# A change to a kernel

A Trainium2 kernel in raw Bass. Each change is traced through the code before it is run; then its result is given, and at the end why.

## The inputs

From the reference program:

~~~python
kernel_name = 'mk_audio_tower_d1_tok_audfeat1024_r4_4cb25a'
~~~

The reference program's inputs, by name, type and shape:

~~~text
x: float32 [32, 375, 256]
L0_tok_Wv: float32 [256, 256]
L0_tok_bv: float32 [256]
L0_tok_Wo: float32 [256, 256]
L0_tok_bo: float32 [256]
L0_tok_decay_w: float32 [32]
L0_attn_wq: float32 [256, 256]
L0_attn_bq: float32 [256]
L0_attn_wk: float32 [256, 256]
L0_attn_bk: float32 [256]
L0_attn_wv: float32 [256, 256]
L0_attn_bv: float32 [256]
L0_attn_wo: float32 [256, 256]
L0_attn_bo: float32 [256]
L0_ffn_router_w: float32 [256, 16]
L0_ffn_wg_r: float32 [16, 256, 64]
L0_ffn_wu_r: float32 [16, 256, 64]
L0_ffn_wd_r: float32 [16, 64, 256]
L0_ffn_wg_s: float32 [2, 256, 128]
L0_ffn_wu_s: float32 [2, 256, 128]
L0_ffn_wd_s: float32 [2, 128, 256]
~~~

## The kernel

This version passes the check below. Parts that the changes do not touch are left out, as marked.

~~~python
from contextlib import ExitStack
import concourse.bass as bass
from concourse import mybir
F32 = mybir.dt.float32
F32R = mybir.dt.float32r
BF16 = mybir.dt.bfloat16
I32 = mybir.dt.int32
U32 = mybir.dt.uint32
ALU = mybir.AluOpType
ACT = mybir.ActivationFunctionType
AX = mybir.AxisListType
P = 128
# ... lines 13 to 15 left out
class Shapes:
    def __init__(self, x, decay_w, wg_r, wg_s):
        self.B, self.S_in, self.D = x.shape
# ... lines 19 to 29 left out
        self.PAGE = P
        pages = (2 * self.B * self.S + self.E * (self.PAGE - 1)) // self.PAGE
        self.PAGES = pages + -pages % 4
        self.ROW_TILES = self.B * self.S // P
        assert self.ROW_TILES * P == self.B * self.S and self.PAGES <= 2 * P
# ... lines 35 to 39 left out
class SharedWeights:
    def __init__(self, sh, sb, sem, router_w, wg_s, wu_s, wd_s):
        self.sh = sh
# ... lines 43 to 49 left out
    def load(self, eng):
        for k in range(2):
            for dst, src in ((self.gate, self.wg_s), (self.up, self.wu_s)):
                eng.dma_start(dst[:, k, :, :], src.rearrange("n (k p) m -> k p n m", k=2)[k])\
# ... lines 54 to 56 left out
def attention_phase(nc, sem, sh, front, experts, h2_dram, x_sorted, y_sorted, pages_cleared,
                    x, tok_Wv, tok_bv, tok_Wo, tok_bo, decay_w, wq, bq, wk, bk, wv, bv, wo, bo):
    S, D, NT, T, B = sh.S, sh.D, sh.NT, sh.T, sh.B
# ... lines 60 to 64 left out
    ROWS = 3 * sh.HD
    with ExitStack() as ctx:
        def sb(name, shape, dt=F32):
            return ctx.enter_context(nc.sbuf_tensor(name, shape, dt))
        bank = [ctx.enter_context(nc.psum_tensor(f"bank{i}", [P, BANK], F32)) for i in range(8)]
        bank_max, bank_exp = bank[0:2], bank[2:4]
        bank_pv = bank[4:6]
        bank_dense = bank[6:8]
        ident = sb("ident", [P, P])
        own_row = sb("own_row", [P, 2, P], BF16)
        causal = sb("causal", [P, 2, 4, P], BF16)
# ... lines 76 to 82 stand in the diff
        w_v = [sb(f"w_v_{s}", [P, 2, D], F32R) for s in ("hi", "lo")]
        w_o = sb("w_o", [P, 2, D])
        bias_mix = sb("bias_mix", [P, D])
        bias_v = sb("bias_v", [P, D])
        bias_o = sb("bias_o", [P, D])
        bias_q = sb("bias_q", [P, 2])
        bias_k = sb("bias_k", [P, 2])
        x_in = [sb(f"x_in{p}", [P, NT, D]) for p in range(2)]
        q_flat, k_flat, mixed, *nT = front
# ... lines 92 to 101 left out
        q_rows = [sb(f"q_rows{p}", [P, 8, S], F32R) for p in range(2)]
        k_rows = [sb(f"k_rows{p}", [P, 8, S], F32R) for p in range(2)]
# ... lines 104 to 116 left out
        rows_loaded = [[sem(f"rows_loaded{p}_{h}") for h in range(2)] for p in range(2)]
        max_loaded = [[sem(f"max_loaded{p}_{h}") for h in range(2)] for p in range(2)]
# ... lines 119 to 144 left out
        raw = {n: flat0[:, 512 * i:512 * (i + 1)].rearrange("p (k d) -> p k d", k=2)
               for i, n in enumerate(("wq", "wk", "wv", "tv", "to"))}
        perm = {n: flat1[:, 512 * i:512 * (i + 1)].rearrange("p (k d) -> p k d", k=2)
                for i, n in enumerate(("wq", "wk"))}
# ... lines 149 to 156 left out
        bias_row = {n: resid[0][0:1, i, :] for i, n in enumerate(("wq", "wk"))}
        bias_perm = {n: out_rows[0][0:1, i, :] for i, n in enumerate(("wq", "wk"))}
# ... lines 159 to 164 left out
        with nc.Block() as block:
# ... lines 166 to 182 left out
            def _(eng):
# ... lines 184 to 206 left out
            def _(eng):
# ... lines 208 to 214 left out
                for c in range(2):
                    rows = slice(64 * c, 64 * c + 64)
                    eng.wait_ge(idents, 1 + 4 * c)
                    for h in range(2):
                        eng.affine_select(out=own_row[rows, h, :], in_=own_row[rows, h, :],
                                          compare_op=ALU.not_equal, fill=1.0, base=64 * h, pattern=[[-1, P]],
                                          channel_multiplier=1).then_inc(idents, 1)
                        eng.affine_select(out=causal[rows, h, :, :], in_=causal[rows, h, :, :],
# ... lines 223 to 226 left out
                eng.memset(zeros[:, :], 0.0)
                eng.memset(moments[:, :, :], 1.0)
                for p in range(2):
                    eng.memset(val[p][:, :, :, :], 1.0)
                    eng.memset(k_rows[p][:, :, :].bitcast(F32), 1.0)
                    eng.memset(q_rows[p][:, :, :].bitcast(F32), 0.0)
            @block.tensor
            def _(eng):
# ... lines 235 to 257 left out
            def _(eng):
# ... lines 259 to 283 left out
                for n, scale in (("wq", sh.HD ** -0.5), ("wk", 1.0)):
                    for e in range(2):
                        for h in range(2):
                            for k in range(2):
                                dst = perm[n][:, k, 128 * e + 64 * h:128 * e + 64 * h + 64]
# ... lines 289 to 291 left out
                            dst = bias_perm[n][:, 128 * e + 64 * h:128 * e + 64 * h + 64]
# ... lines 293 to 309 left out
        class Step:
# ... lines 311 to 322 left out
            def names(b):
                mix, front, maxima, attend, finish = (0 <= b + d < B for d in (3, 2, 1, 0, -1))
# ... lines 325 to 332 left out
            def product(self, name):
                k = self.dense[name]
                return k % 2, k + self.i * (2 * DENSE)
# ... lines 336 to 358 left out
        with nc.Block() as block:
            @block.tensor
            def _(eng):
# ... lines 362 to 368 left out
                def split_product(out, pairs):
                    terms = [(a[i], m[j]) for a, m in pairs for i, j in ((0, 0), (0, 1), (1, 0))]
                    for n, (a, m) in enumerate(terms):
# ... lines 372 to 374 left out
                def split_rows(bank_, out, pairs, first):
                    terms = [(a[i], m[j]) for a, m in pairs for i, j in ((0, 0), (0, 1), (1, 0))]
                    for n, (a, m) in enumerate(terms):
# ... lines 378 to 380 left out
                def conv(st, j):
                    if j == 0:
                        eng.wait_ge(x_loaded[(st.b + 1) % 2], st.turn(3, 32, 32))
                    ps = open_bank(st, f"conv{j}")
                    xs = x_in[(st.b + 1) % 2]
                    for t in range(NT):
                        n = min(BAND, S - t * P)
                        kk = sh.T_in[t]
                        last = eng.matmul(ps[:, t * P:t * P + n], xs[0:kk, t, j * P:(j + 1) * P],
                                          band[0:kk, 0:n], start=(t == 0), stop=(t == NT - 1),
                                          skip_group_check=True)
                    close(last)
                def by_token(st, name, tiles, lhs, rhs):
                    ps = open_bank(st, name)
                    for n, t in enumerate(tiles):
                        tok = slice(t * P, t * P + T[t])
# ... lines 397 to 400 left out
                def hid_rows(st, n):
                    if n == 0:
                        eng.wait_ge(dense_read, st.read_before("conv1"))
                    by_token(st, f"hid{n}", [(0, 1), (2,)][n], mixed, w_mix)
                def normed_T(st, j):
                    ps = open_bank(st, f"nT{j}")
                    if j == 0:
                        eng.wait_ge(normed_done, st.at(2, NT, NT))
                    for t in range(NT):
                        last = eng.transpose(ps[:, t * P:t * P + T[t]], normed[0:T[t], t, j * P:(j + 1) * P],
                                             ident[0:T[t], 0:T[t]])
                    close(last)
                def query_key(st, name, j, w):
                    ps = open_bank(st, f"{name}{j}")
                    if name == "q" and j == 0:
                        par, k = st.product("nT1")
                        eng.wait_ge(dense_read, k + 1)
                    src = nT[st.b % 2]
                    close(split_product(ps[:, 0:S], [([w[0][:, k, j * P:(j + 1) * P], w[1][:, k, j * P:(j + 1) * P]],
                                                      [src[0][:, k, :], src[1][:, k, :]]) for k in range(2)]))
                def values(st, n):
                    by_token(st, f"val{n}", [(0, 1), (2,)][n], nT[(st.b + 1) % 2], w_v)
                def out_rows_(st, n):
                    if n == 0:
                        eng.wait_ge(attn_done, st.at(-1, 2, 2))
                    ps = open_bank(st, f"out{n}")
                    for m, t in enumerate([(0, 1), (2,)][n]):
                        for k in range(2):
                            last = eng.matmul(ps[0:T[t], m * D:(m + 1) * D], attnT[:, k, t * P:t * P + T[t]],
                                              w_o[:, k, :], start=(m == 0 and k == 0), stop=(k == 1),
                                              skip_group_check=True)
                    close(last)
                def max_T(st, half, shift):
                    ps = open_bank(st, f"maxT{half}")
                    eng.wait_ge(max_taken, st.at(shift, GROUPS * UNITS, 2 * UNITS * (half + 1)))
                    for t in range(NT):
                        last = eng.transpose(ps[0:8, t * P:t * P + T[t]], neg_max[0:T[t], t, half, :],
                                             ident[0:T[t], 0:T[t]])
                    close(last)
                def open_max(st, g, u):
                    n = g * UNITS + u
                    if u == 0 and g % 2 == 0:
                        eng.wait_ge(rows_loaded[(st.b + 1) % 2][g // 2], st.turn(1, 224, 224))
                    if not (st.b + 1 == 0 and isinstance(st.i, int) and n < 2):
                        eng.wait_ge(max_taken, st.at(1, GROUPS * UNITS, n - 1))
                def scores_for_max(st, g, u, m):
                    ps = bank_max[(g * UNITS + u) % 2]
                    t, heads = MAX_UNITS[u]
                    q, k = q_rows[(st.b + 1) % 2], k_rows[(st.b + 1) % 2]
                    w = KEYS_OF[t]
                    rows, slot = slice(64 * (g % 2), 64 * (g % 2) + 64), 4 * (g // 2) + heads[m]
                    eng.matmul(ps[0:T[t], m * w:(m + 1) * w], q[rows, slot, t * P:t * P + T[t]],
                               k[rows, slot, 0:w], start=(m == 0), stop=False, skip_group_check=True)
                def hide_later_keys(g, u):
# ... lines 455 to 457 left out
                    rows = slice(64 * (g % 2), 64 * (g % 2) + 64)
                    for h in range(2):
                        part, first = min(64, d - 64 * h), 64 * h
                        dst = ps[0:d, 0:m * w].rearrange("q (m w) -> q m w", w=w)[:, :, t * P + first:t * P + d]
                        group = slice(rows.start, rows.start + part)
                        last = eng.matmul(dst, own_row[group, h, 0:d], causal[group, h, 0:m, first:d],
# ... lines 464 to 471 left out
                def scores_for_exp(st, g, u, m):
                    ps = bank_exp[(g * UNITS + u) % 2]
                    t, heads = EXP_UNITS[u]
                    q, k = q_rows[st.b % 2], k_rows[st.b % 2]
# ... lines 476 to 483 left out
                def scores(st, g, u):
                    if st.maxima:
                        open_max(st, g, u)
                    if st.attend:
                        open_exp(st, g, u)
                    for m in range(4):
                        if st.maxima and m < len(MAX_UNITS[u][1]):
                            scores_for_max(st, g, u, m)
                        if st.attend and m < len(EXP_UNITS[u][1]):
                            scores_for_exp(st, g, u, m)
                    if st.maxima:
# ... lines 495 to 508 left out
                                          probs[g % 2][0:kk, j, OFF[t]:OFF[t] + CUT[t]],
                                          start=(t == 0), stop=(t == NT - 1),
                                          tile_position=(0, 32 * j), skip_group_check=True)
                    if t == NT - 1:
                        last.then_inc(pv_done, 1)
                def step(st):
# ... lines 515 to 523 stand in the diff
                                    products_with_values(st, 3, -1, t)
                                if g > 0 and st.attend:
# ... lines 526 to 550 stand in the diff
            @block.scalar
            def _(eng):
                def take_hi(st, name, dst, rows=P, bias=None):
                    par, k = st.product(name)
                    eng.wait_ge(dense_done, k + 1)
                    src = bank_dense[par][0:rows, 0:S]
                    if bias is None:
                        ins = eng.activation(dst, src, ACT.Copy)
                    else:
                        ins = eng.activation(dst, src, ACT.Identity, bias=bias)
                    ins.then_inc(dense_hi, 1)
                def normalise(st):
                    eng.wait_ge(shift_done, st.at(2, 1, 1))
                    for t in range(NT):
                        eng.activation(normed[0:T[t], t, :], hid[st.b % 2][0:T[t], t, :], ACT.Identity,
                                       bias=shift_by[0:T[t], t:t + 1], scale=rstd[0:T[t], t:t + 1])\
                            .then_inc(normed_done, 1)
                def keep(st, g, shift):
                    half, e = g // 2, 1 - g % 2
                    if not (isinstance(st.i, int) and st.b + shift == 0 and half == 0):
                        eng.wait_ge(joined, st.at(shift, 2, half))
# ... lines 572 to 575 left out
                def exps(st, g, u):
                    n = g * UNITS + u
                    if u == 0 and not (isinstance(st.i, int) and st.b == 0 and g < 2):
                        eng.wait_ge(pv_done, st.at(0, GROUPS, g - 1))
                    eng.wait_ge(exp_scores, st.at(0, GROUPS * UNITS, n + 1))
                    t, heads = EXP_UNITS[u]
                    w = CUT[t]
                    first = heads[0]
# ... lines 584 to 627 stand in the diff
                HALF_1_AT, HALF_0_AT = (10, 11, 12, 13, 16), (22, 24, 25, 26, 27)
                HI = ["maxT1", "nT0", "nT1", "q0", "q1", "k0", "k1", "maxT0", "conv0", "conv1"]
                def take_lo(st, name, dst, hi, rows=P, bias=None):
                    par, k = st.product(name)
                    eng.wait_ge(dense_hi, st.hi_at + [m for m in HI if m in st.dense].index(name) + 1)
                    src = bank_dense[par][0:rows, 0:S]
                    if bias is None:
                        ins = eng.tensor_tensor(dst, src, hi.bitcast(F32), ALU.subtract)
                    else:
                        ins = eng.scalar_tensor_tensor(out=dst, in0=src, scalar=bias, in1=hi.bitcast(F32),
                                                       op0=ALU.add, op1=ALU.subtract)
                    ins.then_inc(dense_read, 1)
                def maxima(st, g, u):
# ... lines 641 to 647 left out
                    dst = neg_max[0:T[t], t, hf, first:first + len(heads)]
                    eng.tensor_reduce(dst, src, AX.X, ALU.max, negate=True).then_inc(max_taken, 1)
                def hid_out(st, n):
                    par, k = st.product(f"hid{n}")
# ... lines 652 to 654 left out
                    for m, t in enumerate([(0, 1), (2,)][n]):
# ... lines 656 to 658 left out
                def norm_stats(st):
                    _, k = st.product("hid1")
# ... lines 661 to 666 left out
                def values(st, n):
                    par, k = st.product(f"val{n}")
                    eng.wait_ge(dense_done, k + 1)
                    for m, t in enumerate([(0, 1), (2,)][n]):
                        dst = val[(st.b + 1) % 2][0:T[t], t, :, :].rearrange("k a (q f) -> k a q f", q=4)[:, :, 0::3, :]
                        src = bank_dense[par][0:T[t], m * D:(m + 1) * D].rearrange("k (a e f) -> k a e f", e=2, f=16)
                        b = bias_v[0:T[t], :].rearrange("k (a e f) -> k a e f", e=2, f=16)
                        last = eng.tensor_tensor(dst, src, b, ALU.add)
                    last.then_inc(dense_read, 1)
                def out_sum(st, n):
# ... lines 677 to 680 left out
                    par, k = st.product(f"out{n}")
                    eng.wait_ge(dense_done, k + 1)
                    for m, t in enumerate([(0, 1), (2,)][n]):
# ... lines 684 to 687 left out
                def gather_sums(st, half, shift, piece):
                    if piece == 0:
                        wait_alone(eng, joined, st.at(shift, 2, half + 1), passed_dve)
                        eng.stream_shuffle(sums[:, :], sums_swapped[:, :], [(i + 16) % 32 for i in range(32)])\
                            .then_inc(sums_ready, 1)
                    else:
                        if piece == 1:
                            eng.wait_ge(sums_ready, st.at(shift, 2, half + 1))
                        cols = slice((piece - 1) * (S // 4), piece * (S // 4))
                        eng.reciprocal(recip[:, cols], sums[:, cols]).then_inc(recip_done, 1)
                def step(st):
                    for n in range(GROUPS * UNITS):
                        g, u = divmod(n, UNITS)
                        if st.maxima:
                            maxima(st, g, u)
                        if st.front and n in (2, 3):
# ... lines 704 to 706 left out
                        if n == 6 and st.attend:
                            take_lo(st, "maxT1", maxT[1][0:8, 1, :], maxT[0][0:8, 1, :], 8)
                        if st.finish and n in HALF_1_AT:
                            gather_sums(st, 1, -1, HALF_1_AT.index(n))
                        if st.maxima and n in (7, 27):
                            values(st, (7, 27).index(n))
                        if st.front and n in (9, 10):
                            j = n - 9
                            take_lo(st, f"nT{j}", nT[st.b % 2][1][:, j, :], nT[st.b % 2][0][:, j, :])
                        if st.front and n in (14, 15):
                            j = n - 14
                            take_lo(st, f"q{j}", q_flat[1][:, j, :], q_flat[0][:, j, :], bias=bias_q[:, j:j + 1])
                        if st.front and n in (18, 19):
                            j = n - 18
                            take_lo(st, f"k{j}", k_flat[1][:, j, :], k_flat[0][:, j, :], bias=bias_k[:, j:j + 1])
                        if n == 21 and st.maxima:
                            take_lo(st, "maxT0", maxT[1][0:8, 0, :], maxT[0][0:8, 0, :], 8)
                        if st.attend and n in HALF_0_AT:
                            gather_sums(st, 0, 0, HALF_0_AT.index(n))
                        if st.finish and n in (23, 24):
                            out_sum(st, n - 23)
                        if st.mix and n in (25, 26):
                            j = n - 25
                            take_lo(st, f"conv{j}", mixed[1][:, j, :], mixed[0][:, j, :])
# ... lines 731 to 738 left out
            def _(eng):
# ... lines 740 to 757 left out
                def normalise(st, half, shift):
                    if shift == 0:
                        if st.finish:
                            _, k = st.product("out1")
# ... lines 762 to 764 left out
                    eng.wait_ge(joined, st.at(shift, 2, half + 1))
                    eng.wait_ge(recip_done, st.at(shift, 8, 4 * half + 4))
                    eng.tensor_tensor(attnT[:, half, :], attn_raw[:, :], recip[:, :], ALU.mult).then_inc(attn_done, 1)
                def join(st, half, shift):
                    if not (isinstance(st.i, int) and st.b + shift == 0 and half == 0):
                        eng.wait_ge(sums_ready, st.at(shift, 2, half))
                        eng.wait_ge(attn_done, st.at(shift, 2, half))
                    eng.wait_ge(even_kept, st.at(shift, 2, half + 1))
                    eng.wait_ge(odd_kept, st.at(shift, 2, half + 1))
# ... lines 774 to 776 left out
                def residual(st):
                    par = (st.b + 1) % 2
                    eng.wait_ge(dense_read, st.read_before("hid1"))
                    if st.finish:
                        _, k = st.product("out1")
# ... lines 782 to 785 left out
                def step(st):
                    if st.front:
                        norm_scale(st)
                    for g in range(GROUPS):
                        if st.attend:
                            for t in reversed(range(NT)):
                                mask(st, g, t)
                        if g == 0 and st.finish:
                            join(st, 1, -1)
                        if g == 1 and st.finish:
                            normalise(st, 1, -1)
                        if g == 2 and st.attend:
                            join(st, 0, 0)
                        if g == 2 and st.maxima:
                            residual(st)
                    if st.attend:
# ... lines 802 to 804 left out
            def _(eng):
                def load_x(st):
                    for shift in (3, 4, 5) if st.b == FIRST else (5,):
                        if isinstance(st.i, int) and st.b + shift + 2 * st.i >= B:
                            continue
                        par = (st.b + shift) % 2
                        if shift == 5:
                            _, k = st.product("conv1")
                            wait_alone(eng, dense_done, k + 1, passed_sp)
                        n = st.b + shift + 2 * st.i
                        full = P * (NT - 1)
                        eng.dma_start(x_in[par][:, 0:NT - 1, :],
# ... lines 817 to 841 stand in the diff
                    eng.wait_ge(dense_read, k + 1)
                    for c in range(2):
                        for part in range(2):
                            row_ = 64 * c + ROWS + part
                            eng.dma_start(q_rows[par][row_:row_ + 1, 4 * half:4 * half + 4, :].bitcast(F32),
                                          maxT[part][4 * c:4 * c + 4, half, :].bitcast(F32)).then_inc(max_loaded[par][half], 16)
                def load_experts(st):
                    for h in range(2):
                        eng.wait_ge(rows_loaded[st.b % 2][h], st.turn(0, 224, 224))
                    eng.wait_ge(dense_read, st.read_before("val1"))
                    experts.load(eng)
                def store(st):
# ... lines 854 to 856 left out
                    _, k = st.product("out1")
                    wait_alone(eng, dense_read, k + 1, passed_sp)
                    eng.dma_start(h2_dram[n, 0:full, :].rearrange("(t p) d -> p t d", p=P),
                                  out_rows[par][:, 0:NT - 1, :]).then_inc(stored[par], 16)
                    eng.dma_start(h2_dram[n, full:, :], out_rows[par][0:T[-1], NT - 1, :]).then_inc(stored[par], 16)
                def step(st):
                    if st.attend:
                        max_rows(st, 1, 0)
# ... lines 865 to 871 stand in the diff
                        store(st)
# ... lines 873 to 879 stand in the diff
                eng.wait_ge(pages_cleared, 32 * B)
class Step:
    def __init__(self, b, i=0, unroll=1):
        self.b, self.i, self.unroll = b, i, unroll
        self.static = isinstance(i, int)
# ... lines 885 to 888 left out
    def at(self, shift, per=1, c=0):
# ... lines 890 to 892 left out
def routing_phase(nc, sem, sh, experts, routed, base, h2_dram, x_sorted, route_dram, page_dram):
    D, E, NS = sh.D, sh.E, sh.NS
    TOKENS = sh.B * sh.S
    TILES = 4
    PAGE = sh.PAGE
# ... lines 898 to 903 left out
    def group_rows(rows):
        whole = rows[0:FULL * TILES * P, :].rearrange("(g p t) f -> g p t f", p=P, t=TILES)
        rest = rows[FULL * TILES * P:, :].rearrange("(p t) f -> p t f", t=REST)
# ... lines 907 to 913 left out
    with ExitStack() as ctx:
        def sb(name, shape, dt=F32):
            return ctx.enter_context(nc.sbuf_tensor(name, shape, dt))
# ... lines 917 to 929 left out
        nT = [sb(f"r_normedT{p}", [P, 2, TILES * P]) for p in range(2)]
# ... lines 931 to 1017 left out
        with nc.Block() as block:
            @block.tensor
            def _(eng):
                eng.wait_ge(r_consts, 1)
                eng.wait_ge(experts.loaded, experts.LOADS)
                def router(st):
                    src = nT[(st.b + 1) % 2]
# ... lines 1025 to 1047 left out
                def normed_T(st):
                    eng.wait_ge(normed_done, st.at(2, 1, 1))
                    for j in range(2):
                        if not st.before(2, 1):
                            eng.wait_ge(nT_done, st.at(2, 2, j - 1))
                        for t in range(tiles(st, 2)):
                            last = eng.transpose(bank_T[j][:, t * P:(t + 1) * P],
                                                 normed[(st.b + 2) % 4][:, t, j * P:(j + 1) * P], ident[:, :])
                        last.then_inc(T_done, 1)
# ... lines 1057 to 1093 left out
            def _(eng):
                routed.load(eng)
                def normalise(st):
# ... lines 1097 to 1100 left out
                    for t in range(tiles(st, 2)):
                        last = eng.activation(normed[(st.b + 2) % 4][:, t:t + 1, :], rows_of(st, 2, t, 1), ACT.Identity,
                                              bias=shift_by[par][:, t:t + 1], scale=rstd[par][:, t:t + 1])
# ... lines 1104 to 1116 left out
                def keep_T(st, j):
                    n = tiles(st, 2) * P
                    eng.wait_ge(T_done, st.at(2, 2, j + 1))
                    eng.activation(nT[st.b % 2][:, j, 0:n], bank_T[j][:, 0:n], ACT.Copy).then_inc(nT_done, 1)
# ... lines 1121 to 1141 left out
            def _(eng):
# ... lines 1143 to 1172 left out
                def result(st, half):
# ... lines 1174 to 1177 left out
                    rows = rows_of(st, -1, 2 * half, 2).rearrange("p t d -> p (t d)")
# ... lines 1179 to 1195 left out
                def one_hots(st):
                    n = tiles(st, 1)
                    eng.wait_ge(top_step, st.at(1, TOP, 3))
                    eng.tensor_tensor(chosen_of[(st.b + 1) % 2][:, 0:n, :, :], expert_no[:, 0:n, :, :],
                                      top_nof[:, 0:n, :].rearrange("p t (k a) -> p t k a", a=1)
                                      .broadcast_to([P, n, 2, E]), ALU.is_equal).then_inc(top_step, 1)
# ... lines 1202 to 1209 left out
                def shift_logits(st):
# ... lines 1211 to 1215 left out
                    eng.tensor_tensor(shifted[:, 0:n, E:E + 2], top[:, 0:n, 0:2],
                                      top[:, 0:n, 0:1].broadcast_to([P, n, 2]), ALU.subtract).then_inc(shifted_done, 1)
# ... lines 1218 to 1278 left out
                def chosen_slots(st):
                    n = tiles(st, 0)
                    eng.wait_ge(slot_step, st.at(0, SLOT, 4))
                    eng.tensor_tensor(slot_parts[:, 0:n, :, :], chosen_of[st.b % 2][:, 0:n, :, :],
                                      slot_of[:, 0:n, :].rearrange("p t (a e) -> p t a e", a=1)
                                      .broadcast_to([P, n, 2, E]), ALU.mult).then_inc(slot_step, 1)
# ... lines 1285 to 1288 left out
                def slots(st):
# ... lines 1290 to 1387 left out
            def _(eng):
# ... lines 1389 to 1438 left out
            def _(eng):
# ... lines 1440 to 1471 left out
        self.sh, self.sources = sh, (wg_r, wu_r, wd_r)
# ... lines 1473 to 1485 left out
def pages_phase(nc, sem, sh, routed, base, x_sorted, y_sorted, route_dram, page_dram, out_rows):
    D, E, MR = sh.D, sh.E, sh.MR
# ... lines 1488 to 1492 left out
    RING = 4
# ... lines 1494 to 1510 left out
    with ExitStack() as ctx:
        def sb(name, shape, dt=F32):
            return ctx.enter_context(nc.sbuf_tensor(name, shape, dt))
# ... lines 1514 to 1555 left out
        with nc.Block() as block:
            @block.tensor
            def _(eng):
# ... lines 1559 to 1566 left out
                def transposes(st):
                    rows = x_rows[(st.b + 2) % RING]
# ... lines 1569 to 1623 left out
            def _(eng):
# ... lines 1625 to 1662 left out
            def _(eng):
# ... lines 1664 to 1713 left out
            def _(eng):
# ... lines 1715 to 1739 left out
            def _(eng):
# ... lines 1741 to 1778 left out
def audio_tower(nc, x, tok_Wv, tok_bv, tok_Wo, tok_bo, decay_w, wq, bq, wk, bk, wv, bv, wo, bo,
                router_w, wg_r, wu_r, wd_r, wg_s, wu_s, wd_s, out):
    sh = Shapes(x, decay_w, wg_r, wg_s)
# ... lines 1782 to 1786 left out
    x_sorted = dram("x_sorted", [sh.PAGES * sh.PAGE, sh.D])
    y_sorted = dram("y_sorted", [sh.PAGES * sh.PAGE, sh.D])
    page_dram = dram("page_dram", [2, P, 1], I32)
    with ExitStack() as ctx:
        def sem(name):
            return ctx.enter_context(nc.semaphore(name))
        def sb(name, shape, dt=F32):
            return ctx.enter_context(nc.sbuf_tensor(name, shape, dt))
        pages_cleared = sem("pages_cleared")
        experts = SharedWeights(sh, sb, sem, router_w, wg_s, wu_s, wd_s)
        with ExitStack() as first_use:
            front = [[first_use.enter_context(nc.sbuf_tensor(f"{name}_{part}", [P, 2, sh.S], F32R))
                      for part in ("hi", "lo")] for name in ("q_flat", "k_flat", "mixed", "normedT0", "normedT1")]
            attention_phase(nc, sem, sh, front, experts, h2_dram, x_sorted, y_sorted, pages_cleared,
# ... lines 1801 to 1803 left out
        routing_phase(nc, sem, sh, experts, routed, base, h2_dram.rearrange("b s d -> (b s) d"), x_sorted,
                      route_dram, page_dram)
        pages_phase(nc, sem, sh, routed, base, x_sorted, y_sorted, route_dram, page_dram,
# ... lines 1807 to 1826 left out
~~~

## The check

Each version is built for the chip and then run in the instruction-level simulator with its race detector on. The run must end, and the outputs must be finite and agree with the reference within bounds. A version can fail by a data race, a semaphore race, a deadlock, NaN or inf, wrong values, a read of memory that it has not written, or a refusal by the build. The simulator fills memory that was never written with NaN and refuses most reads of bytes that still belong to an earlier tile.

## Change 1, to the kernel above

~~~diff
--- before.py
+++ after.py
@@ -76,7 +76,8 @@
         band = sb("band", [P, BAND])
         strip_half = sb("strip_half", [P, 2])
         minus_half = sb("minus_half", [P, NT])
-        zeros = sb("zeros", [P, D])
+        FILL = sh.PAGES * sh.PAGE * D // (B * P * 2)
+        zeros = sb("zeros", [P, FILL])
         w_mix = [sb(f"w_mix_{s}", [P, 2, D], F32R) for s in ("hi", "lo")]
         w_q = [sb(f"w_q_{s}", [P, 2, D], F32R) for s in ("hi", "lo")]
         w_k = [sb(f"w_k_{s}", [P, 2, D], F32R) for s in ("hi", "lo")]
@@ -515,9 +516,8 @@
                     for n in range(GROUPS * UNITS):
                         g, u = divmod(n, UNITS)
                         scores(st, g, u)
-                        if n == 1 and st.front:
-                            hid_rows(st, 0)
-                            hid_rows(st, 1)
+                        if n in (1, 2) and st.front:
+                            hid_rows(st, n - 1)
                         if u == 4:
                             for t in range(NT):
                                 if g == 0 and st.finish:
@@ -526,25 +526,20 @@
                                     products_with_values(st, g - 1, 0, t)
                         if n == 5 and st.attend:
                             max_T(st, 1, 0)
-                        if n == 5 and st.maxima:
+                        if n == 6 and st.maxima:
                             values(st, 0)
-                        if n == 8 and st.front:
-                            normed_T(st, 0)
-                            normed_T(st, 1)
-                        if n == 13 and st.front:
-                            query_key(st, "q", 0, w_q)
-                            query_key(st, "q", 1, w_q)
-                        if n == 17 and st.front:
-                            query_key(st, "k", 0, w_k)
-                            query_key(st, "k", 1, w_k)
+                        if n in (8, 9) and st.front:
+                            normed_T(st, n - 8)
+                        if n in (13, 14) and st.front:
+                            query_key(st, "q", n - 13, w_q)
+                        if n in (17, 18) and st.front:
+                            query_key(st, "k", n - 17, w_k)
                         if n == 20 and st.maxima:
                             max_T(st, 0, 1)
-                        if n == 22 and st.finish:
-                            out_rows_(st, 0)
-                            out_rows_(st, 1)
-                        if n == 24 and st.mix:
-                            conv(st, 0)
-                            conv(st, 1)
+                        if n in (22, 23) and st.finish:
+                            out_rows_(st, n - 22)
+                        if n in (24, 25) and st.mix:
+                            conv(st, n - 24)
                         if n == 27 and st.maxima:
                             values(st, 1)
                 run_steps(eng, step)
@@ -584,44 +579,44 @@
                     eng.activation(probs[g % 2][0:T[t], first:first + len(heads), OFF[t]:OFF[t] + w],
                                    bank_exp[n % 2][0:T[t], 0:len(heads) * w].rearrange("k (m w) -> k m w", w=w),
                                    ACT.Exp).then_inc(exp_done, 1)
-                def clear_pages(st):
-                    n = sh.PAGES * sh.PAGE // (B * 48)
-                    for rows in (x_sorted, y_sorted):
-                        eng.dma_start(rows.rearrange("(b p r) d -> b p r d", b=B, p=48)[st.b + 2 * st.i],
-                                      zeros[0:48, :].rearrange("p (r d) -> p r d", r=1).broadcast_to([48, n, D]))\
-                            .then_inc(pages_cleared, 16)
+                def clear_pages(st, rows):
+                    cleared = rows.rearrange("r d -> (r d)").rearrange("(b p a c) -> b p a c", b=B, p=P, a=2)
+                    eng.dma_start(cleared[st.b + 2 * st.i],
+                                  zeros[:, :].rearrange("p (a c) -> p a c", a=1).broadcast_to([P, 2, FILL]))\
+                        .then_inc(pages_cleared, 16)
                 def step(st):
                     for n in range(GROUPS * UNITS):
                         g, u = divmod(n, UNITS)
                         if st.attend:
                             exps(st, g, u)
-                        if n == 2 and st.attend:
-                            clear_pages(st)
+                        if n == 9 and st.attend:
+                            clear_pages(st, x_sorted)
+                        if n == 11 and st.attend:
+                            clear_pages(st, y_sorted)
                         if n == 5 and st.attend:
                             take_hi(st, "maxT1", maxT[0][0:8, 1, :], 8)
                         if n == 5 and st.finish:
                             keep(st, 3, -1)
                         if n == 6 and st.front:
                             normalise(st)
-                        if st.front and n == 8:
-                            for j in range(2):
-                                take_hi(st, f"nT{j}", nT[st.b % 2][0][:, j, :])
+                        if st.front and n in (8, 9):
+                            take_hi(st, f"nT{n - 8}", nT[st.b % 2][0][:, n - 8, :])
                         if st.front and n == 13:
                             if not (isinstance(st.i, int) and st.b == -2):
                                 for h in range(2):
                                     eng.wait_ge(rows_loaded[(st.b + 1) % 2][h], st.turn(1, 224, 224))
-                            for j in range(2):
-                                take_hi(st, f"q{j}", q_flat[0][:, j, :], bias=bias_q[:, j:j + 1])
+                        if st.front and n in (13, 14):
+                            j = n - 13
+                            take_hi(st, f"q{j}", q_flat[0][:, j, :], bias=bias_q[:, j:j + 1])
                         if n in (12, 19, 26) and st.attend:
                             keep(st, (12, 19, 26).index(n), 0)
-                        if st.front and n == 17:
-                            for j in range(2):
-                                take_hi(st, f"k{j}", k_flat[0][:, j, :], bias=bias_k[:, j:j + 1])
+                        if st.front and n in (17, 18):
+                            j = n - 17
+                            take_hi(st, f"k{j}", k_flat[0][:, j, :], bias=bias_k[:, j:j + 1])
                         if n == 20 and st.maxima:
                             take_hi(st, "maxT0", maxT[0][0:8, 0, :], 8)
-                        if st.mix and n == 24:
-                            for j in range(2):
-                                take_hi(st, f"conv{j}", mixed[0][:, j, :])
+                        if st.mix and n in (24, 25):
+                            take_hi(st, f"conv{n - 24}", mixed[0][:, n - 24, :])
                 run_steps(eng, step)
             @block.vector
             def _(eng):
@@ -817,25 +812,26 @@
                                       x[n, 0:full, :].rearrange("(t p) d -> p t d", p=P)).then_inc(x_loaded[par], 16)
                         eng.dma_start(x_in[par][0:sh.T_in[-1], NT - 1, :], x[n, full:, :])\
                             .then_inc(x_loaded[par], 16)
-                def rows(st, half):
+                def rows(st, half, name):
                     par = st.b % 2
+                    flat, dst, order = (q_flat, q_rows, (0, 0, 1)) if name == "q" else (k_flat, k_rows, (0, 1, 0))
                     if half == 0:
-                        _, k = st.product("k1")
+                        _, k = st.product(f"{name}1")
                         wait_alone(eng, dense_read, k + 1, passed_sp)
-                    if st.attend:
+                    if st.attend and name == "q":
                         eng.wait_ge(exp_done, st.at(0, GROUPS * UNITS, 2 * UNITS * (half + 1)))
-                    for flat, dst, order in ((q_flat, q_rows, (0, 0, 1)), (k_flat, k_rows, (0, 1, 0))):
+                    for c in range(2):
+                        for n, part in enumerate(order):
+                            eng.dma_start(dst[par][64 * c + 16 * n:64 * c + 16 * n + 16, 4 * half:4 * half + 4, :]
+                                          .bitcast(F32),
+                                          flat[part][64 * half:64 * half + 64, c, :].bitcast(F32)
+                                          ).then_inc(rows_loaded[par][half], 16)
+                    if name == "q":
                         for c in range(2):
-                            for n, part in enumerate(order):
-                                eng.dma_start(dst[par][64 * c + 16 * n:64 * c + 16 * n + 16, 4 * half:4 * half + 4, :]
-                                              .bitcast(F32),
-                                              flat[part][64 * half:64 * half + 64, c, :].bitcast(F32)
-                                              ).then_inc(rows_loaded[par][half], 16)
-                    for c in range(2):
-                        at, slots = 64 * c + ROWS, slice(4 * half, 4 * half + 4)
-                        eng.dma_start(q_rows[par][at:at + 2, slots, :].bitcast(F32),
-                                      q_rows[par][at + 2:at + 4, slots, :].bitcast(F32)
-                                      ).then_inc(rows_loaded[par][half], 16)
+                            at, slots = 64 * c + ROWS, slice(4 * half, 4 * half + 4)
+                            eng.dma_start(q_rows[par][at:at + 2, slots, :].bitcast(F32),
+                                          q_rows[par][at + 2:at + 4, slots, :].bitcast(F32)
+                                          ).then_inc(rows_loaded[par][half], 16)
                 def max_rows(st, half, shift):
                     par = (st.b + shift) % 2
                     _, k = st.product(f"maxT{half}")
@@ -865,7 +861,8 @@
                     if isinstance(st.i, int) and st.real == B - 1:
                         load_experts(st)
                     if st.front:
-                        rows(st, 0)
+                        rows(st, 0, "q")
+                        rows(st, 0, "k")
                     if st.maxima:
                         max_rows(st, 0, 1)
                     if st.finish:
@@ -873,7 +870,8 @@
                     if st.mix:
                         load_x(st)
                     if st.front:
-                        rows(st, 1)
+                        rows(st, 1, "q")
+                        rows(st, 1, "k")
                 run_steps(eng, step)
                 for par in range(2):
                     eng.wait_ge(stored[par], 32 * (B // 2))
~~~

### Trace

1. Hunks in order.
 - `zeros` grows from `[P, D]` to `[P, FILL]` (SBUF).
 - Tensor queue: hid, nT, q, k, out and conv pairs are spread over two units each; `values(st, 0)` moves from n=5 to n=6 (two `bank_dense` banks, `dense_done`, `dense_read`).
 - Scalar queue: `clear_pages` takes one DRAM target, reshapes it, and runs at n=9 and n=11 (`pages_cleared`); `take_hi` pairs are spread the same way (`dense_hi`).
 - SP queue: `rows` is split by name q/k, with its own `dense_read` wait (`rows_loaded`, `exp_done`, `q_rows`, `k_rows`).
 - The step calls q then k for each half.

2. Is the new `FILL` exact? The old view `"(b p r) d -> b p r d"` with b=B, p=48 needs PAGES·128 = B·48·r. The new c is PAGES·128·256/(B·128·2) = PAGES·128/B = 48r when D=256 (512-wide slices split by k=2 give d=256). So c = FILL exactly, and `cleared[b]` is [128, 2, FILL], the shape of the broadcast source. The B blocks tile the tensor without a gap.

3. Who writes the wider `zeros`? `eng.memset(zeros[:, :], 0.0)` covers all FILL columns, in the first `nc.Block`; the DMAs are in the second. No column is left unwritten. The step-0 dimension is on the source only; the Trainium skill allows a repeated source and warns only about a repeated destination. Each run is FILL·4 bytes, contiguous, 256 runs in all over 128 partitions, far from the descriptor limit.

4. Does the growth matter for space? Three token tiles give S between 257 and 384, so the routed rows are two per token plus padding, and FILL is several hundred to roughly a thousand. The growth is a few KiB per partition. The total cannot be formed from the printed lines, since `probs`, the flat buffers and the experts are left out. This stays a residual risk.

5. Is the order of dense products kept? Before: hid0 hid1 maxT1 val0 nT0 nT1 q0 q1 k0 k1 maxT0 out0 out1 conv0 conv1 val1. After, by n: 1, 2, 5, 6, 8, 9, 13, 14, 17, 18, 20, 22, 23, 24, 25, 27. The sequence is the same, so `st.product` numbers and bank parities hold. Scalar: maxT1 5, nT 8/9, q 13/14, k 17/18, maxT0 20, conv 24/25, which is the order of `HI`, so the `dense_hi` counts in `take_lo` still name the right copy.

6. Can a later issue unit deadlock against the vector queue, which runs `maxima(n)` first? The vector consumes hid at 2, 3; maxT1 at 6; val0 at 7; nT at 9, 10; q at 14, 15; k at 18, 19; maxT0 at 21; out at 23, 24; conv at 25, 26; val1 at 27. Each follows the tensor unit that now issues it by one, or shares unit 27 after its scores. `open_max` at n needs `max_taken` n−1, that is, maxima up to n−2, so the tensor is never held for a vector item that needs a product not yet issued.

7. The bank reuse, taking the two-bank alternation as a need for product k−2 to be read: `open_bank` itself is left out. val0 (n=6) needs hid1, read at vector 3. nT1 (n=9) needs val0, read at 7. q1 (14) needs nT1, read at 10. out1 (23) needs maxT0, read at 21. conv1 (25) needs out1, read at 24: the vector reaches that after `maxima(24)`, whose scores precede conv1. No cycle.

8. Does the scalar queue close a loop? At n=9 it runs `exps(9)`, then `take_hi` nT1. The tensor issues scores 9, then nT1. At 14 and 25 the same. At n=13 the `rows_loaded` waits still precede q0, so q1, k0 and k1 later on that queue remain behind them. The previous step's SP loads wait for `exp_done` 2·UNITS·2 of that step, already reached before this unit. No cycle.

9. Can hid1's delay to n=2 starve `norm_scale` on the Pool queue, which precedes the masks? Vector `hid_out` 1 comes at 3, after scores 3, which needs no masks. Masks are first needed for this step's products at n=11 (`g > 0`, u=4); those at n=4 use the previous step's masks. `normalise` on scalar is at n=6, before nT0 at 8. It closes.

10. Is q read by the DMA before it is complete? `rows(st, 0, "q")` waits `dense_read` at q1+1. That increment comes from vector `take_lo` q1, which itself waits `dense_hi` for q1. Hence both hi and lo for both j are written. For k the wait names k1. Half 1 follows on the SP queue behind those waits.

11. Does the k copy lose its guard, `if st.attend and name == "q"`? SP runs `rows(…,"q")` with the `exp_done` wait immediately before `rows(…,"k")` for the same half, so the wait blocks both. With UNITS=7 (28 units: the vector and scalar schedules end at 27), half 0 waits for 14 exps, those of g=0 and g=1, which alone read slots 0–3 of this parity. Half 1 waits for 28. The concurrent max scores read the other parity, `(st.b + 1) % 2`. The earlier q copy therefore overwrites nothing live.

12. `rows_loaded` counts: q 6 + k 6 + 2 resets = 14 DMAs, 14·16 = 224, as the waits demand. All waits are for the full 224, so completion order among the DMAs does not matter. The reset copies rows 48–49 from 50–51; the q copies end at row 47, so the two touch different bytes. The old max rows there were consumed before `exp_done`, and the next `max_rows` comes only after scores that waited 224.

13. Rewriting `q_flat` and `k_flat` next step: the scalar waits both halves' 224 at n=13, except at b=−2 where no DMA preceded. The vector's lo writes sit behind `dense_hi`. It closes. An extra `wait_alone` with `passed_sp` occurs per step; its body is left out, but its use already varies with `load_x` and `store` being conditional, so no fixed count is visible.

14. `pages_cleared` still gets 2·16 per attended step, matching `32 * B`. Moving the DMAs later changes no reader inside this phase, and SP waits for the total at its end.

15. Forecast: no fault follows from the printed lines. The riskiest new access is the earlier `q_rows` copy; `eng.wait_ge(exp_done, st.at(0, GROUPS * UNITS, 2 * UNITS * (half + 1)))` closes it, and SP queue order extends that to `k_rows`. What remains is SBUF space and unseen uses of `zeros`. A pass is expected.

Verdict before the run: it passes the check (chance of passing: 86 in 100).

### Result

The version passed the check. It also gave the right result on a Trainium2 chip.

## Why change 1 passed

A near version deadlocked:

~~~text
DeadlockException: Deadlock detected!
simulate(): machine quiescent with 5 timeline(s) still parked — deadlock:
  The program has branches, so an instruction said to be still to come may never run.
  Core 0: SP is stuck at I-6933 (UnconditionalBranch, just after kernel.py:861): pages_cleared (Sem100) is 512 and must be >= 1024. Everything found on this core that adds to it has run; ACT I-4484 (DMACopy, kernel.py:590) is the last in program order.
[cut]
~~~

From that version to this one (the hunks that bear on the fault; 7 others are left out):

~~~diff
--- before.py
+++ after.py
@@ -585,10 +580,9 @@
                                    bank_exp[n % 2][0:T[t], 0:len(heads) * w].rearrange("k (m w) -> k m w", w=w),
                                    ACT.Exp).then_inc(exp_done, 1)
-                def clear_pages(st):
-                    n = sh.PAGES * sh.PAGE // (B * 48)
-                    for rows in (x_sorted,):
-                        eng.dma_start(rows.rearrange("(b p r) d -> b p r d", b=B, p=48)[st.b + 2 * st.i],
-                                      zeros[0:48, :].rearrange("p (r d) -> p r d", r=1).broadcast_to([48, n, D]))\
-                            .then_inc(pages_cleared, 16)
+                def clear_pages(st, rows):
+                    cleared = rows.rearrange("r d -> (r d)").rearrange("(b p a c) -> b p a c", b=B, p=P, a=2)
+                    eng.dma_start(cleared[st.b + 2 * st.i],
+                                  zeros[:, :].rearrange("p (a c) -> p a c", a=1).broadcast_to([P, 2, FILL]))\
+                        .then_inc(pages_cleared, 16)
                 def step(st):
                     for n in range(GROUPS * UNITS):
@@ -596,6 +590,8 @@
                         if st.attend:
                             exps(st, g, u)
-                        if n == 2 and st.attend:
-                            clear_pages(st)
+                        if n == 9 and st.attend:
+                            clear_pages(st, x_sorted)
+                        if n == 11 and st.attend:
+                            clear_pages(st, y_sorted)
                         if n == 5 and st.attend:
                             take_hi(st, "maxT1", maxT[0][0:8, 1, :], 8)
~~~

The rule comes from the code: the SP queue ends with `eng.wait_ge(pages_cleared, 32 * B)`, so each of the B attended steps must add 32. The change splits the clearing into two calls in different units, so it could most easily have broken by losing one increment. Two lines keep the count: `clear_pages(st, x_sorted)` at n=9 and `clear_pages(st, y_sorted)` at n=11. Each issues one DMA that ends in `.then_inc(pages_cleared, 16)`.

The near version looped `for rows in (x_sorted,):`, one DMA per step. Its message says `pages_cleared` is 512 and must be >= 1024. From 32·B = 1024, B is 32, and 32·16 = 512, so every increment had run and half were missing. The message says that everything found that adds to it has run, and names the ACT DMACopy as the last. SP therefore waits for ever. `y_sorted` would also have gone uncleared there; what that does to the output was not run.

The new shape is exact as well: with D = 256, `FILL` = PAGES·128/32 = 4·PAGES, and the memset covers `zeros[:, :]` in the earlier block. The split `rows` still makes 6 + 6 + 2 = 14 DMAs, 14·16 = 224, and the q call's `exp_done` wait stands ahead of the k call on the same queue.

The trace in hindsight. Step 14 decided it: two DMAs of 16 per attended step against `32 * B`. Steps 2 and 3 close the new shape and step 11 the moved row copies. 

Recounted: `FILL` = 48r, 14 loads giving 224, and the bank chain hid1, val0, nT1, maxT0, out1.

Steps resting on left-out lines include 4 (the space total), 7 (`open_bank`), 9 (the masks and the statistics between `hid_out` and `norm_scale`), 11 (the slots that `scores_for_exp` reads) and 13 (the body of `wait_alone`). The pass settles the open doubts, that the wider `zeros` fits and that the extra `passed_sp` use stays consistent; the chip run also gave the right result.

To carry over. When a DMA helper that looped over several targets is split into separate calls, multiply the increments per step by the steps and compare the product with the final wait on that semaphore.
